# A change to a kernel

A Trainium2 kernel in raw Bass. Each change is traced through the code before it is run; then its result is given, and at the end why.

## The inputs

From the reference program:

~~~python
kernel_name = 'mk_cond_seq_d4_seqx_r4_a05c5b'
~~~

The reference program's inputs, by name, type and shape:

~~~text
x: float32 [4, 512, 512]
cond_2048: float32 [4, 512]
pos_BxS: int32 [4, 512]
mask_1x1xSxS_ff0: float32 [1, 1, 512, 512]
L0_cond_W_ada: float32 [1024, 512]
L0_cond_b_ada: float32 [1024]
L0_cond_Wq: float32 [512, 512]
L0_cond_Wkd: float32 [128, 512]
L0_cond_Wku: float32 [128, 128]
L0_cond_Wvu: float32 [128, 128]
L0_cond_Wo: float32 [512, 512]
L1_cond_ln1_w: float32 [512]
L1_cond_ln1_tw: float32 [512, 512]
L1_cond_ln2_w: float32 [512]
L1_cond_ln2_tw: float32 [512, 512]
L1_cond_Wq: float32 [512, 512]
L1_cond_Wk: float32 [64, 512]
L1_cond_Wv: float32 [64, 512]
L1_cond_Wo: float32 [512, 512]
L1_cond_Wg: float32 [2048, 512]
L1_cond_Wu: float32 [2048, 512]
L1_cond_Wd: float32 [512, 2048]
L2_cond_Wqkv: float32 [1536, 512]
L2_cond_q_bias: float32 [512]
L2_cond_v_bias: float32 [512]
L2_cond_scale_mul_log: float32 [1, 16, 1, 1]
L2_cond_Wproj: float32 [512, 512]
L2_cond_bproj: float32 [512]
L2_cond_Wada: float32 [3072, 512]
L2_cond_bada: float32 [3072]
L2_cond_Wfc1: float32 [2048, 512]
L2_cond_bfc1: float32 [2048]
L2_cond_Wfc2: float32 [512, 2048]
L2_cond_bfc2: float32 [512]
L3_cond_W1: float32 [8, 64, 256]
L3_cond_b1: float32 [8, 256]
L3_cond_W2: float32 [8, 256, 64]
L3_cond_b2: float32 [8, 64]
L3_cond_emb_W: float32 [512, 1024]
L3_cond_emb_b: float32 [1024]
L3_cond_ln_g: float32 [512]
L3_cond_ln_b: float32 [512]
L3_cond_out_W: float32 [512, 512]
L3_cond_out_b: float32 [512]
~~~

## The kernel

This version passes the check below. Parts that the changes do not touch are left out, as marked.

~~~python
from contextlib import ExitStack
from dataclasses import dataclass
import numpy as np
import concourse.bass as bass
from concourse import mybir
F32 = mybir.dt.float32
F32R = mybir.dt.float32r
I32 = mybir.dt.int32
ALU = mybir.AluOpType
ACT = mybir.ActivationFunctionType
AX_X = mybir.AxisListType.X
P = 128
B, T, D = 4, 512, 512
C = D // P
# ... lines 15 to 20 left out
NAMES = ("pe", "act", "dve", "pool")
class Step:
    n = {}
    def pe(self, k, e, b, at): pass
    def act(self, k, e, b, at): pass
    def dve(self, k, e, b, at): pass
    def pool(self, k, e, b, at): pass
def start_wait(k, e, at, *names, but={}):
    for name in names:
# ... lines 30 to 48 stand in the diff
        inc(e.tensor_scalar(ang, kk, k.freq[:, 0:1], None, ALU.mult))
        for src, parts, out in ((ang, (s.C1, s.C2, s.C3), k.work[:, 4, :]), (r, (s.C1, s.C2), k.work[:, 5, :])):
            inc(e.tensor_scalar(kk, src, 1 / (2 * np.pi), s.MAGIC, ALU.mult, ALU.add))
            inc(e.tensor_scalar(kk, kk, s.MAGIC, None, ALU.subtract))
# ... lines 53 to 76 stand in the diff
        s.i = {}
        for stage, b, name, kind, index in seq:
            s.orders[name].append((stage, b, kind, index))
            s.i[(stage.name, b, kind, index)] = (name, len(s.orders[name]))
        s.n = {n: len(order) for n, order in s.orders.items()}
    def waiter(s, k, at):
        past = dict.fromkeys(NAMES, 0)
        def after(name, b, kind, index):
            who, n = s.i[(name, b, kind, index)]
            if n <= past[who]:
                return []
            past[who] = n
            return [(k.done[who], at[who] + n)]
        return after
    def pe(s, k, e, b, at):
        start_wait(k, e, at, "act", "dve", "pool")
        after = s.waiter(k, at)
        for stage, batch, kind, index in s.orders["pe"]:
            stage.pe(k, e, batch, kind, index, after)
    def act(s, k, e, b, at):
        start_wait(k, e, at, "act", "dve", "pe", "pool")
        after = s.waiter(k, at)
        for stage, batch, kind, index in s.orders["act"]:
            stage.act(k, e, batch, kind, index, after)
    def dve(s, k, e, b, at):
        start_wait(k, e, at, "act", "dve", "pe", "pool")
        after = s.waiter(k, at)
        for stage, batch, kind, index in s.orders["dve"]:
            stage.dve(k, e, batch, kind, index, after)
    def pool(s, k, e, b, at):
        start_wait(k, e, at, "act", "dve", "pe", "pool")
        after = s.waiter(k, at)
# ... lines 109 to 116 stand in the diff
        squares = [("act", "square", c) for c in range(C)]
        scales = [("dve", "scale", c) for c in range(C)]
# ... lines 119 to 128 left out
    def reader(s, kind, index):
        return ("centre", C - 1) if kind == "mean" else ("log", 0)
    def pe(s, k, e, b, kind, i, after):
        bank = s.tab.claim(e, s, b, kind, i, after)
        for due in after(s.name, b, "xsum" if kind == "mean" else "vsum", 2):
            e.wait_ge(*due)
# ... lines 135 to 140 stand in the diff
                        e.wait_ge(*due)
# ... lines 142 to 155 left out
    def act(s, k, e, b, kind, c, after):
# ... lines 157 to 176 left out
        elif kind == "inverse":
            for due in after(s.name, b, "log", 0):
                e.wait_ge(*due)
            ins = e.activation(k.rstd, k.sd, ACT.Exp, scale=-0.5)
# ... lines 181 to 186 stand in the diff
                e.wait_ge(*due)
# ... lines 188 to 191 left out
    def dve(s, k, e, b, kind, c, after):
# ... lines 193 to 203 left out
        else:
            for due in after(s.name, b, "inverse", 0):
                e.wait_ge(*due)
            if s.rms:
                for key in s.h_free(b):
                    for due in after(*key):
# ... lines 210 to 215 stand in the diff
                                         op0=ALU.mult, op1=ALU.mult)
# ... lines 217 to 224 left out
class SideLinear:
    def __init__(s, name, groups):
        s.name, s.groups = name, groups
    def beats(s, b):
        return [[("pe", "mm", g), (group.by, "put", g)] for g, group in enumerate(s.groups)]
    def reader(s, kind, g):
        return ("put", g)
    def pe(s, k, e, b, kind, g, after):
        group = s.groups[g]
        bank = s.tab.claim(e, s, b, kind, g, after)
        if group.load and b == 0:
            e.wait_ge(*group.load)
        for columns, lhsT, rhs, start, stop, needs in group.mats(b):
            for key in needs:
                for due in after(*key):
                    e.wait_ge(*due)
            mm = e.matmul(bank[:, columns], lhsT, rhs, start=start, stop=stop)
        mm.then_inc(k.done["pe"], 1)
    def put_waits(s, e, b, g, after):
        for due in after(s.name, b, "mm", g):
            e.wait_ge(*due)
        for key in s.groups[g].free(b) if s.groups[g].free else ():
            for due in after(*key):
                e.wait_ge(*due)
    def act(s, k, e, b, kind, g, after):
        s.put_waits(e, b, g, after)
        s.groups[g].put(e, b, s.tab.at[(s.name, b, "mm", g)]).then_inc(k.done["act"], 1)
    def dve(s, k, e, b, kind, g, after):
# ... lines 253 to 259 stand in the diff
                for g in range(len(s.tiles(b)))]
    def reader(s, kind, g):
        return ("sin", g)
    def pe(s, k, e, b, kind, g, after):
# ... lines 264 to 269 stand in the diff
            e.wait_ge(*due)
# ... lines 271 to 286 stand in the diff
                e.wait_ge(*due)
# ... lines 288 to 291 left out
class SideQK:
    def __init__(s, name, z, ready):
        s.name, s.z, s.ready = name, z, ready
    def beats(s, b):
        tiles = [(w, c) for c in range(C) for w in range(2)]
# ... lines 297 to 300 left out
    def reader(s, kind, index):
        return ("guard", 0) if kind == "sum" else ("scale", index)
# ... lines 303 to 340 left out
            ins = e.tensor_scalar(k.sd, s.tab.at[(s.name, b, "sum", 1)], 1e-24, None, ALU.max)
# ... lines 342 to 352 left out
    def __init__(s, name, up, down, hide, y, b1, b2, loaded, x_ready, hide_free, y_free):
        s.name, s.up, s.down, s.hide, s.y, s.b1, s.b2 = name, up, down, hide, y, b1, b2
        s.loaded, s.x_ready, s.hide_free, s.y_free = loaded, x_ready, hide_free, y_free
# ... lines 356 to 364 left out
    def reader(s, kind, index):
        return ("gelu", index) if kind == "up" else ("put", index)
# ... lines 367 to 370 left out
        bank = s.tab.claim(e, s, b, kind, index, after)
# ... lines 372 to 408 left out
    def dve(s, k, e, b, kind, index, after):
        for due in after(s.name, b, "down", index):
            e.wait_ge(*due)
        for key in s.y_free(b):
            for due in after(*key):
                e.wait_ge(*due)
        e.tensor_scalar(s.y(b, index), s.tab.at[(s.name, b, "down", index)], s.b2[:, index:index + 1], None, ALU.add)\
            .then_inc(k.done["dve"], 1)
# ... lines 417 to 422 left out
        s.prob_fresh, s.turned_fresh = prob_fresh, turned_fresh
        s.k_loaded, s.biased = k_loaded, bias_loaded is not None
# ... lines 425 to 439 left out
        c, _, i, hl = s.units[u]
# ... lines 441 to 490 left out
    def reader(s, kind, u):
        return {"scores": (s.released, u), "turn": ("copy", u), "spread": ("divide", u), "values": ("out", u // 2)}[kind]
    def copy_waits(s, e, k, b, u, after):
        for due in after(s.name, b, "turn", u):
# ... lines 495 to 500 left out
        for key in s.turned_fresh if b == 0 else ():
# ... lines 502 to 504 left out
        _, ip, i, hl = s.units[u]
# ... lines 506 to 515 left out
        for key in s.prob_fresh if b == 0 else ():
# ... lines 517 to 571 left out
    tab.at, tab.before, read_by, sums, turns, sides = {}, {}, {}, {}, 0, 0
    for ops, side_banks in segments:
        for stage, b, name, kind, index in ops:
# ... lines 575 to 597 left out
    def claim(e, stage, b, kind, index, after):
        key = (stage.name, b, kind, index)
        if key in tab.before:
            for due in after(*tab.before[key]):
                e.wait_ge(*due)
        return tab.at[key]
    tab.claim = claim
    return Woven([op for ops, _ in segments for op in ops])
def fold(parts, *streams):
    behind = {}
    for first, last, beats in streams:
        for i, ops in enumerate(beats):
            behind.setdefault(first + (2 * i + 1) * (last - first) // (2 * len(beats)), []).extend(ops)
    return [op for i, ops in enumerate(parts) for op in ops + behind.get(i, [])]
def weave(tab, mains, sides, opening=(), closing=()):
# ... lines 613 to 623 left out
    for m, count in enumerate(per):
# ... lines 625 to 627 left out
    seen = [0] * (len(mains) + 1)
# ... lines 629 to 636 left out
    def turn(t, i):
        for h, b, u in units(t)[i:i + 1]:
            seq.append((h, b, "pe", "turn", u))
# ... lines 640 to 681 left out
    def __init__(s, name, h, high, low, ready, free):
        s.name, s.h, s.high, s.low, s.ready, s.free = name, h, high, low, ready, free
    def beats(s, b):
        return [[("act", "high", c), ("dve", "low", c)] for c in range(C)]
    def act(s, k, e, b, kind, c, after):
        for due in after(*s.ready(b, c)):
            e.wait_ge(*due)
        for key in s.free(b):
            for due in after(*key):
                e.wait_ge(*due)
        e.activation(s.high(b, c), s.h(b, c), ACT.Copy).then_inc(k.done["act"], 1)
    def dve(s, k, e, b, kind, c, after):
        for due in after(s.name, b, "high", c):
            e.wait_ge(*due)
        for key in s.free(b):
            for due in after(*key):
                e.wait_ge(*due)
        e.tensor_tensor(s.low(b, c), s.h(b, c), s.high(b, c).bitcast(F32), ALU.subtract).then_inc(k.done["dve"], 1)
# ... lines 700 to 702 left out
        s.name, s.gated, s.W, s.pieces, s.staged, s.loaded = name, gated, W, pieces, staged, loaded
# ... lines 704 to 708 left out
        s.steps = [(0, 0), (0, 1), (1, 0), (1, 1), (0, 2), (0, 3), (1, 2), (1, 3)] + \
# ... lines 710 to 736 left out
    def bank(s, kind, index):
        return s.ups * index[1] + index[2] if kind == "up" else 4 + index[1] % 2
    def reader(s, kind, index):
        if kind == "up":
            return ("gate" if s.gated and index[2] else "act", index[:2])
        return ("add", index)
    def pe(s, k, e, b, kind, index, after):
        bank = s.tab.claim(e, s, b, kind, index, after)
# ... lines 745 to 769 left out
        for key in [(s.name, b, "down", (st - 2, C - 1))] if st >= 2 else s.hidden_free:
# ... lines 771 to 793 left out
        if kind in ("high", "low"):
# ... lines 795 to 839 left out
def conditioned_stack(nc, a, out):
    ctx = ExitStack()
    with ctx:
        def sb(name, shape, dt=F32):
            return ctx.enter_context(nc.sbuf_tensor("sb_" + name, shape, dt))
        def sem(name):
            return ctx.enter_context(nc.semaphore(name))
        k = Kit()
        psum = ctx.enter_context(nc.psum_tensor("banks", [P, 8, 512], F32))
        k.bank = lambda i: psum[:, i, :]
        x = sb("x", [P, C, B, T])
        k.hN = sb("hN", [P, C, T])
# ... lines 852 to 854 left out
        k.ident = sb("ident", [P, P])
        k.ones = sb("ones", [P, P])
        k.strip = sb("strip", [P, 2, 32])
        k.freq = sb("freq", [P, 1])
        k.nmax = sb("nmax", [P, 2, 64])
# ... lines 860 to 866 stand in the diff
        cols = sb("cols", [P, 80])
        eps5 = sb("eps5", [P, 1])
        eps6 = sb("eps6", [P, 1])
        comb = sb("comb", [P, 6, C, B])
        def place(name, offset, shape, dt=F32):
            with ExitStack() as scope:
                if offset:
                    scope.enter_context(nc.sbuf_tensor(f"sb_{name}_offset", [P, offset], F32))
                return scope.enter_context(nc.sbuf_tensor("sb_" + name, shape, dt))
        W = place("W", 0, [P, 8192])
        k.bias = place("bias", 8192, [P, TT, T])
        k.Pr = place("Pr", 10240, [P, 6, T])
        k.R = place("R", 13312, [P, 2, 2, C, T])
        A = place("A", 21504, [P, 2, C, T])
        PT = place("PT", 30464, [P, 2, 4, TT, 2 * P])
        k.cosr = place("cos", 25600, [P, T])
        k.sinr = place("sin", 26112, [P, T])
        k.table = place("table", 26624, [P, 3, T])
# ... lines 885 to 891 stand in the diff
        pair_at = ((13312, 15360), (8192, 21504), (23552, 30464), (32512, 6144))
# ... lines 893 to 896 left out
        tiles = place("tiles", 37632, [P, 2, T])
# ... lines 898 to 910 left out
        low = lambda b, c: HL[b][:, c, :]
# ... lines 912 to 918 stand in the diff
        k.l_pos = sem("l_pos")
        l_vb = sem("l_vb")
        l_cs = sem("l_cs")
        l_wq1 = sem("l_wq1")
        l_k = sem("l_k")
        l_qk2, l_v2, l_wo2 = sem("l_qk2"), sem("l_v2"), sem("l_wo2")
        l_m = [sem(f"l_m{i}") for i in range(2)]
        s_zero = sem("s_zero")
        s_out = sem("s_out")
# ... lines 928 to 931 left out
        hN = lambda b, c: k.hN[:, c, :]
# ... lines 933 to 935 left out
        COLS = [("L1_cond_ln1_w", 4), ("L1_cond_ln2_w", 4), ("L2_cond_q_bias", 4), ("L2_cond_bproj", 4),
                ("L2_cond_bfc1", 16), ("L2_cond_bfc2", 4), ("L3_cond_b1", 16), ("L3_cond_b2", 4),
                ("L3_cond_ln_g", 4), ("L3_cond_ln_b", 4), ("L3_cond_out_b", 4)]
        col, o = {}, 0
# ... lines 940 to 942 left out
        MODB = [("L0_cond_b_ada", 0, 8), ("L2_cond_bada", 16, 24), ("L3_cond_emb_b", 40, 8)]
        def view(w, base, width, n=C):
            return w[:, base:base + n * width].rearrange("p (c m) -> p c m", c=n)
        wq0, wkd, wo0 = view(W, 0, D), view(W, 2048, P), view(W, 2560, D)
# ... lines 947 to 949 left out
        wv2 = [view(W, 2048, D, 2), view(W, 5120, D, 2)]
# ... lines 951 to 1032 stand in the diff
            return [(full, w[:, c, g * P:(g + 1) * P], src(c), c == 0, c == C - 1, needs(c)) for c in range(C)]
        def act_copy(dst, scale=1.0, bias=None):
# ... lines 1035 to 1044 left out
        LAST = 4 * NCH - 1
# ... lines 1046 to 1081 left out
        def post(n, w, gamma=None, free=None, load=None):
# ... lines 1083 to 1092 stand in the diff
                  free=lambda b: [("norm0", b, "var", 0)], load=load0)] + [
# ... lines 1094 to 1098 left out
            Group(lambda b: [(full, wku, latent, True, True, [("proj0", b, "put", 0)])], "act",
# ... lines 1100 to 1114 stand in the diff
                  free=qk_free("heads1"), load=(l_w[1], 48))] + [
            Group(lambda b, g=g: product(wq1, g, hsrc, scaled("norm1", b)), "act",
                  act_copy(lambda b, g=g: rq(b, g), 0.125), free=qk_free("heads1"), load=(l_wq1, 16)) for g in range(C)] + [
            Group(lambda b: [(slice(j * 64, (j + 1) * 64), k.hN[:, c, j * P:(j + 1) * P], wv1[:, c, :], c == 0, c == C - 1,
                              [("norm1", b, "scale", c)]) for j in range(TT) for c in range(C)], "dve",
# ... lines 1120 to 1126 stand in the diff
        post1 = post(1, wo1)
# ... lines 1128 to 1133 left out
        def among(*parts):
            placed = [((2 * i + 1) / (2 * len(part)), n, ops) for n, part in enumerate(parts)
                      for i, ops in enumerate(part)]
            return [ops for _, _, ops in sorted(placed, key=lambda entry: entry[:2])]
# ... lines 1138 to 1144 stand in the diff
            sides01.append(([] if m else pre(1, 0)) + pre(m + 1, 1) + among(late, pre(m + 1, 2), pre(m + 2, 0)) + [[]])
        def mlp_norm(n, A, Bias, before_h, before_t, spare=(), **more):
# ... lines 1147 to 1212 left out
        def among3(step):
# ... lines 1214 to 1220 stand in the diff
                l_m_at[layer].append(seen[n % 2])
# ... lines 1222 to 1226 left out
        def mlp(n, gated, W, staged, pieces, norm, pair, before, hbias=None, gamma=None):
# ... lines 1228 to 1242 left out
        tab = Kit()
        tab.units, tab.groups, tab.group_number = [], [], {}
# ... lines 1245 to 1247 left out
        attention01 = weave(tab, [(heads0, b) for b in range(B)] + [(heads1, b) for b in range(B)], sides01,
                            closing=[[], first[0], [], first[1], first[2], first[3]])
        qk = beats((qk2, 0))
        hidden1 = fold(parts[:start[LAST + 1]], (0, 3, beats((post1, 3))), (2, 3, mlp1.split(1)),
# ... lines 1252 to 1258 left out
        attention2 = weave(tab, [(heads2, b) for b in range(B)], sides2, opening=qk[7:],
                           closing=[[], first[0], [], first[1]])
        hidden2 = fold(parts, (0, 2, beats((pair2, 1))), (0, 4, beats((post2, 3))), (2, 3, mlp2.split(1)),
# ... lines 1262 to 1280 stand in the diff
                    continue
# ... lines 1282 to 1291 left out
                    body(0)
# ... lines 1293 to 1319 stand in the diff
                for c in range(C):
                    if c == C - 1:
                        e.wait_ge(l_k, 16 * (15 * b + 12))
                    for strip in range(4 if c < C - 1 else 3):
                        e.dma_start(k.R[32 * strip:32 * strip + 32, b % 2, 1, c, :], heads[32 * c:32 * c + 32, :])\
# ... lines 1325 to 1331 stand in the diff
                for q in range(4):
                    lanes, batch = slice(32 * q, 32 * q + 32), slice(32 * b, 32 * b + 32)
                    e.dma_start(k.cosr[lanes, :], k.table[batch, 0, :]).then_inc(l_cs, 16)
                    e.dma_start(k.sinr[lanes, :], k.table[batch, 1 if q % 2 else 2, :]).then_inc(l_cs, 16)
                if b == 0:
                    e.dma_start(wq1, rows("L1_cond_Wq")).then_inc(l_wq1, 16)
            for j in range(NCH):
# ... lines 1339 to 1343 left out
                for w, name in enumerate(("L1_cond_Wg", "L1_cond_Wu")):
                    e.dma_start(wup[:, :, w, :], rows(name)[:, :, j * HC:(j + 1) * HC]).then_inc(l_m[0], 16)
                if j:
                    done("mlp1", 0, "low", 2 * j - 1)
                e.dma_start(staged1[1][:].rearrange("p (t m) -> p t m", t=2),
                            rows("L1_cond_Wd")[:, 2 * j:2 * j + 2, :]).then_inc(l_m[1], 16)
# ... lines 1350 to 1355 left out
            e.dma_start(wq2, wqkv[:, :, 0:D]).then_inc(l_qk2, 16)
# ... lines 1357 to 1361 left out
            e.dma_start(k.bias[:], a["mask"].rearrange("(i p) t -> p i t", p=P)).then_inc(l_bias[1], 16)
            done(*mlp_up("mlp1", ended[3])[0])
            e.dma_start(wo2, rows("L2_cond_Wproj")).then_inc(l_wo2, 16)
            for j in range(NCH):
# ... lines 1366 to 1371 left out
                e.dma_start(staged2[j % 2][:, 0:C * HC].rearrange("p (c m) -> p c m", c=C),
                            rows("L2_cond_Wfc1")[:, :, j * HC:(j + 1) * HC]).then_inc(l_m[j % 2], 16)
                e.dma_start(staged2[j % 2][:, C * HC:C * HC + 2 * D].rearrange("p (t m) -> p t m", t=2),
                            rows("L2_cond_Wfc2")[:, 2 * j:2 * j + 2, :]).then_inc(l_m[j % 2], 16)
                if j == 3:
# ... lines 1377 to 1382 left out
                    e.dma_start(wout3[:], rows("L3_cond_out_W")).then_inc(l_w3, 16)
            for b in range(B):
                done("out3", b, "put", C - 1)
                e.dma_start(out[:, :, b, :], x[:, :, b, :]).then_inc(s_out, 16)
# ... lines 1387 to 1433 stand in the diff
    column = lambda v: np.ascontiguousarray(v.reshape(-1, P).T)
# ... lines 1435 to 1451 left out
def _constants():
    f = np.float32
    eye = np.eye(P, dtype=f)
# ... lines 1455 to 1457 left out
    for w in range(2):
# ... lines 1459 to 1464 stand in the diff
    f32 = (1.0 / f(10000.0) ** (np.arange(0, 32, 2, dtype=f) / f(32))).astype(f)
# ... lines 1466 to 1486 left out
~~~

## The check

Each version is built for the chip and then run in the instruction-level simulator with its race detector on. The run must end, and the outputs must be finite and agree with the reference within bounds. A version can fail by a data race, a semaphore race, a deadlock, NaN or inf, wrong values, a read of memory that it has not written, or a refusal by the build. The simulator fills memory that was never written with NaN and refuses most reads of bytes that still belong to an earlier tile.

## Change 1, to the kernel above

~~~diff
--- before.py
+++ after.py
@@ -30,19 +30,24 @@
         n = at[name] - but.get(name, 0)
         if n > 0:
             e.wait_ge(k.done[name], n)
-class Angles(Step):
-    n = {"dve": 15, "act": 2}
+class Angles:
     C1 = 6.28125
     C2 = float(np.float32(2 * np.pi - 6.28125))
     C3 = float(2 * np.pi - 6.28125 - float(np.float32(2 * np.pi - 6.28125)))
     MAGIC = 12582912.0
     TOP = 3.1415925
-    def dve(s, k, e, b, at):
-        done = [0]
+    name = "angles"
+    def dve(s, k, e, b, kind, index, after):
+        if kind == "negate":
+            for due in after(s.name, b, "sin", 0):
+                e.wait_ge(*due)
+            e.tensor_scalar(k.table[:, 2, :], k.table[:, 1, :], -1.0, None, ALU.mult).then_inc(k.done["dve"], 1)
+            return
+        steps = [0]
         def inc(ins):
-            done[0] += 1
-            ins.then_inc(k.done["dve"], 1)
-            e.wait_ge(k.done["dve"], at["dve"] + done[0])
+            steps[0] += 1
+            ins.then_inc(k.s_angle, 1)
+            e.wait_ge(k.s_angle, steps[0])
         e.wait_ge(k.l_pos, 16 * (B + 1))
         ang, kk, r = (k.work[:, i, :] for i in range(3))
         inc(e.tensor_copy(kk, k.pos))
@@ -53,24 +58,81 @@
             for part in parts:
                 inc(e.scalar_tensor_tensor(out=r, in0=kk, scalar=-part, in1=src, op0=ALU.mult, op1=ALU.add))
                 src = r
-            inc(e.tensor_scalar(out, r, s.TOP, -s.TOP, ALU.min, ALU.max))
             if len(parts) == 3:
+                inc(e.tensor_scalar(out, r, s.TOP, -s.TOP, ALU.min, ALU.max))
                 inc(e.tensor_scalar(r, r, float(np.pi / 2), None, ALU.add))
-        e.wait_ge(k.done["act"], at["act"] + 1)
-        inc(e.tensor_scalar(k.table[:, 2, :], k.table[:, 1, :], -1.0, None, ALU.mult))
-        assert done[0] == s.n["dve"], done
-    def act(s, k, e, b, at):
-        e.wait_ge(k.done["dve"], at["dve"] + s.n["dve"] - 1)
-        e.activation(k.table[:, 1, :], k.work[:, 4, :], ACT.Sin).then_inc(k.done["act"], 1)
-        e.activation(k.table[:, 0, :], k.work[:, 5, :], ACT.Sin).then_inc(k.done["act"], 1)
-class Ordered(Step):
-    def number(s, orders):
-        s.orders = orders
-        s.i = {op: (name, n + 1) for name, order in orders.items() for n, op in enumerate(order)}
-        s.n = {name: len(order) for name, order in orders.items()}
-    def wait(s, k, e, at, kind, index):
-        name, n = s.i[(kind, index)]
-        e.wait_ge(k.done[name], at[name] + n)
+        e.tensor_scalar(out, r, s.TOP, -s.TOP, ALU.min, ALU.max).then_inc(k.done["dve"], 1)
+    def act(s, k, e, b, kind, index, after):
+        for due in after(s.name, b, "reduce", 0):
+            e.wait_ge(*due)
+        src, out = (k.work[:, 4, :], k.table[:, 1, :]) if kind == "sin" else (k.work[:, 5, :], k.table[:, 0, :])
+        e.activation(out, src, ACT.Sin).then_inc(k.done["act"], 1)
+class Ada:
+    name = "ada"
+    def __init__(s, cond, w, loaded, rows, sel, mod, modb, plus, combs, first_loaded, cols_loaded, cond_loaded):
+        s.cond, s.w, s.loaded, s.rows, s.sel, s.mod, s.modb = cond, w, loaded, rows, sel, mod, modb
+        s.plus, s.combs = plus, combs
+        s.first_loaded, s.cols_loaded, s.cond_loaded = first_loaded, cols_loaded, cond_loaded
+    def block(s, j):
+        return [(s, 0, "pe", "block", j), (s, 0, "act", "row", j)]
+    def turn(s, j):
+        return [(s, 0, "pe", "turn", j), (s, 0, "dve", "mod", j)]
+    def reader(s, kind, j):
+        return ("row" if kind == "block" else "mod", j)
+    def pe(s, k, e, b, kind, j, after):
+        bank = s.tab.claim(e, s, b, kind, j, after)
+        if kind == "block":
+            if j == 0:
+                e.wait_ge(*s.first_loaded)
+                e.wait_ge(*s.cond_loaded)
+            if j == 4:
+                for due in after(s.name, b, "silu", 0):
+                    e.wait_ge(*due)
+            e.wait_ge(*s.loaded(j))
+            for c in range(C):
+                mm = e.matmul(bank[32 * c:32 * c + 32, :], s.cond[:, int(j >= 4), c, :], s.w(j)[:, c, :],
+                              start=True, stop=True)
+        else:
+            for due in after(s.name, b, "row", j):
+                e.wait_ge(*due)
+            for t in range(4):
+                mm = e.matmul(bank[:, B * t:B * t + B], s.rows[:, j % 2, t * P:(t + 1) * P], s.sel, start=True, stop=True)
+        mm.then_inc(k.done["pe"], 1)
+    def act(s, k, e, b, kind, j, after):
+        if kind == "silu":
+            e.wait_ge(*s.cond_loaded)
+            ins = e.activation(s.cond[:, 1, :, 0:B], s.cond[:, 0, :, 0:B], ACT.Silu)
+        elif kind == "row":
+            for due in after(s.name, b, "block", j):
+                e.wait_ge(*due)
+            if j >= 2:
+                for due in after(s.name, b, "turn", j - 2):
+                    e.wait_ge(*due)
+            ins = e.activation(s.rows[:, j % 2, :], s.tab.at[(s.name, b, "block", j)], ACT.Copy)
+        else:
+            e.wait_ge(*s.cols_loaded)
+            ins = e.activation(k.smul[:], k.smul[:], ACT.Exp)
+        ins.then_inc(k.done["act"], 1)
+    def dve(s, k, e, b, kind, j, after):
+        if kind == "mod":
+            for due in after(s.name, b, "turn", j):
+                e.wait_ge(*due)
+            if j == 0:
+                e.wait_ge(*s.first_loaded)
+            tiles = slice(4 * j, 4 * j + 4)
+            bank = s.tab.at[(s.name, b, "turn", j)][:, 0:4 * B].rearrange("p (t b) -> p t b", b=B)
+            ins = e.scalar_tensor_tensor(out=s.mod[:, tiles, :], in0=bank, scalar=s.plus[j],
+                                         in1=s.modb[:, tiles].unsqueeze(2).to_broadcast([P, 4, B]),
+                                         op0=ALU.add, op1=ALU.add)
+        else:
+            out, x, y, op, needs = s.combs[j]
+            if j == 0:
+                e.wait_ge(*s.cols_loaded)
+            for key in needs:
+                for due in after(s.name, b, *key):
+                    e.wait_ge(*due)
+            ins = e.tensor_tensor(out, x, y, op)
+        ins.then_inc(k.done["dve"], 1)
 class Woven(Step):
     def __init__(s, seq):
         s.orders = {n: [] for n in NAMES}
@@ -109,8 +171,10 @@
         for stage, batch, kind, index in s.orders["pool"]:
             stage.pool(k, e, batch, kind, index, after)
 class SideNorm:
-    def __init__(s, name, x, h, A, Bias, eps, x_ready, h_free, t_free, rms=False, extra=None, func=None, root=False):
-        s.h, s.func, s.root = h, func or ACT.Identity, root
+    def __init__(s, name, x, h, A, Bias, eps, x_ready, h_free, t_free, rms=False, extra=None, func=None, root=False,
+                 mod_ready=(), x_loaded=None):
+        s.x_loaded = x_loaded
+        s.h, s.func, s.root, s.mod_ready = h, func or ACT.Identity, root, mod_ready
         s.name, s.x, s.A, s.Bias, s.eps, s.rms, s.extra = name, x, A, Bias, eps, rms, extra
         s.x_ready, s.h_free, s.t_free = x_ready, h_free, t_free
     def beats(s, b):
@@ -135,6 +199,8 @@
         e.matmul(bank, k.ones[:], k.t1[:, 0, :], start=True, stop=True).then_inc(k.done["pe"], 1)
     def pool(s, k, e, b, kind, i, after):
         if kind == "xsum" and i < 2:
+            if s.x_loaded and i == 0:
+                e.wait_ge(*s.x_loaded(b))
             for c in (2 * i, 2 * i + 1):
                 for key in s.x_ready(b, c):
                     for due in after(*key):
@@ -181,6 +247,9 @@
         elif kind == "shift":
             for due in after(s.name, b, "scale", c):
                 e.wait_ge(*due)
+            for key in s.mod_ready:
+                for due in after(*key):
+                    e.wait_ge(*due)
             ins = e.activation(s.h(b, c), s.h(b, c), s.func, bias=s.Bias(b, c), scale=1.0)
         else:
             for due in after(s.name, b, "xsum", 1):
@@ -210,6 +279,9 @@
                         e.wait_ge(*due)
             else:
                 for due in after(s.name, b, "square", c):
+                    e.wait_ge(*due)
+            for key in s.mod_ready:
+                for due in after(*key):
                     e.wait_ge(*due)
             src = s.x(b, c) if s.rms else s.h(b, c)
             ins = e.scalar_tensor_tensor(out=s.h(b, c), in0=src, scalar=s.A(b, c), in1=k.rstd,
@@ -253,7 +325,7 @@
         s.put_waits(e, b, g, after)
         s.groups[g].put(e, b, s.tab.at[(s.name, b, "mm", g)]).then_inc(k.done["dve"], 1)
 class SideRope:
-    def __init__(s, name, tiles, ready, perm, tmp_free, loaded=None):
+    def __init__(s, name, tiles, ready, perm, tmp_free, loaded):
         s.name, s.tiles, s.ready, s.perm, s.tmp_free, s.loaded = name, tiles, ready, perm, tmp_free, loaded
     def beats(s, b):
         return [[("pe", "perm", g), ("dve", "sin", g), ("pool", "cos", g), ("pool", "add", g)]
@@ -264,6 +336,8 @@
         bank = s.tab.claim(e, s, b, kind, g, after)
         for due in after(*s.ready(b, g)):
             e.wait_ge(*due)
+        if g == 0 and b == 0:
+            e.wait_ge(*s.loaded(b))
         e.matmul(bank, s.perm, s.tiles(b)[g], start=True, stop=True).then_inc(k.done["pe"], 1)
     def dve(s, k, e, b, kind, g, after):
         for due in after(s.name, b, "perm", g):
@@ -271,16 +345,16 @@
         for key in [(s.name, b, "add", g - 2)] if g >= 2 else s.tmp_free(b):
             for due in after(*key):
                 e.wait_ge(*due)
-        if s.loaded and g == 0:
-            e.wait_ge(s.loaded, 16 * 8 * (b + 1))
+        if g == 0:
+            e.wait_ge(*s.loaded(b))
         e.tensor_tensor(k.ropet[:, g % 2, :], s.tab.at[(s.name, b, "perm", g)], k.sinr[:], ALU.mult).then_inc(k.done["dve"], 1)
     def pool(s, k, e, b, kind, g, after):
         z = s.tiles(b)[g]
         if kind == "cos":
             for due in after(s.name, b, "perm", g):
                 e.wait_ge(*due)
-            if s.loaded and g == 0:
-                e.wait_ge(s.loaded, 16 * 8 * (b + 1))
+            if g == 0:
+                e.wait_ge(*s.loaded(b))
             ins = e.tensor_tensor(z, z, k.cosr[:], ALU.mult)
         else:
             for due in after(s.name, b, "sin", g):
@@ -860,7 +934,6 @@
         k.sums = sb("sums", [P, 2, 64])
         k.rsum = sb("rsum", [P, 2, 64])
         k.smul = sb("smul", [P, C])
-        cond = sb("cond", [P, 2, C, B])
         ADA = 48
         mod = sb("mod", [P, ADA, B])
         modb = sb("modb", [P, ADA])
@@ -885,7 +958,10 @@
         k.ropet = place("ropet", 28160, [P, 2, T])
         perm = place("perm", 29184, [P, 2, P])
         V01 = place("V01", 29440, [P, 2, T])
-        k.WM = place("WM", 30464, [P, 2, 2048])
+        wada = [place(f"wada{i}", 30464 + 2048 * i, [P, C, D]) for i in range(3)]
+        ada_rows = place("ada_rows", 36608, [P, 2, D])
+        cond = place("cond", 37632, [P, 2, C, 32])
+        sel = place("sel", 37888, [P, B])
         V2 = [place(f"V2{i}", o, [P, TT, D]) for i, o in enumerate((25600, 28416))]
         vbias = place("vbias", 27648, [P, T])
         k.spread = place("spread", 28160, [P, 2, P])
@@ -912,7 +988,10 @@
         k.work = A[:, :, :, :].rearrange("p v c t -> p (v c) t")
         k.pos = k.work[:, 6, :].bitcast(I32)
         k.done = {n: sem(n + "_done") for n in NAMES}
-        l_x, l_const, l_cond = sem("l_x"), sem("l_const"), sem("l_cond")
+        l_x = [sem(f"l_x{b}") for b in range(B)]
+        l_first, l_rope, l_cols, l_cond = sem("l_first"), sem("l_rope"), sem("l_cols"), sem("l_cond")
+        l_ada = [sem(f"l_ada{i}") for i in range(3)]
+        k.s_angle, l_wo0 = sem("s_angle"), sem("l_wo0")
         l_w = [sem(f"l_w{i}") for i in range(2)]
         l_w3 = sem("l_w3")
         l_bias = [sem(f"l_bias{i}") for i in range(2)]
@@ -951,82 +1030,21 @@
         def rows(name):
             return a[name].rearrange("(c p) m -> p c m", p=P)
         hsrc = lambda c: k.hN[:, c, :]
-        ADA_BLOCKS = ADA * P // D
-        class Ada(Ordered):
-            def __init__(s):
-                pe, act = [], [("silu", 0)]
-                for j in range(ADA_BLOCKS + 1):
-                    if j < ADA_BLOCKS:
-                        pe.append(("block", j))
-                        act.append(("row", j))
-                    if j >= 1:
-                        pe.append(("turn", j - 1))
-                act.append(("scales", 0))
-                s.number({"pe": pe, "act": act, "dve": [("eps", 0), ("eps", 1)]})
-            def pe(s, k, e, b, at):
-                e.wait_ge(l_cond, 16)
-                for kind, j in s.orders["pe"]:
-                    if kind == "block":
-                        if j == 4:
-                            s.wait(k, e, at, "silu", 0)
-                        if j >= 2:
-                            s.wait(k, e, at, "row", j - 2)
-                        e.wait_ge(l_m[j % 2], 16 * (j // 2 + 1))
-                        w = k.WM[:, j % 2, 0:C * D].rearrange("p (c m) -> p c m", c=C)
-                        for c in range(C):
-                            mm = e.matmul(k.bank(1 + j % 2)[0:B, :], cond[:, int(j >= 4), c, :], w[:, c, :],
-                                          start=c == 0, stop=c == C - 1)
-                    else:
-                        if j == 0:
-                            e.wait_ge(l_const, 16 * n_const)
-                        s.wait(k, e, at, "row", j)
-                        for t in range(4):
-                            mm = e.transpose(k.bank(0)[:, B * (4 * j + t):B * (4 * j + t + 1)],
-                                             k.hN[0:B, j % C, t * P:(t + 1) * P], k.ident[0:B, 0:B])
-                    mm.then_inc(k.done["pe"], 1)
-            def act(s, k, e, b, at):
-                e.wait_ge(l_cond, 16)
-                for kind, j in s.orders["act"]:
-                    if kind == "silu":
-                        ins = e.activation(cond[:, 1, :, :], cond[:, 0, :, :], ACT.Silu)
-                    elif kind == "row":
-                        s.wait(k, e, at, "block", j)
-                        if j >= C:
-                            s.wait(k, e, at, "turn", j - C)
-                        ins = e.activation(k.hN[0:B, j % C, :], k.bank(1 + j % 2)[0:B, :], ACT.Copy)
-                    else:
-                        e.wait_ge(l_const, 16 * n_const)
-                        ins = e.activation(k.smul[:], k.smul[:], ACT.Exp)
-                    ins.then_inc(k.done["act"], 1)
-            def dve(s, k, e, b, at):
-                e.memset(eps5[:], 1e-5).then_inc(k.done["dve"], 1)
-                e.memset(eps6[:], 1e-6).then_inc(k.done["dve"], 1)
-        ada = Ada()
-        class Mods(Step):
-            n = {"dve": 13}
-            def dve(s, k, e, b, at):
-                done = [0]
-                def inc(ins):
-                    done[0] += 1
-                    ins.then_inc(k.done["dve"], 1)
-                    e.wait_ge(k.done["dve"], at["dve"] + done[0])
-                def wide(ap):
-                    return ap.unsqueeze(2).to_broadcast([P, C, B])
-                start_wait(k, e, at, "pe", "dve", "act")
-                e.wait_ge(l_const, 16 * n_const)
-                inc(e.tensor_copy(mod[:].rearrange("p t b -> p (t b)"), k.bank(0)[:, 0:ADA * B]))
-                inc(e.tensor_tensor(mod[:], mod[:], modb[:].unsqueeze(2).to_broadcast([P, ADA, B]), ALU.add))
-                for t0, n in ((0, 4), (8, 8), (24, 8), (40, 4)):
-                    m = mod[:, t0:t0 + n, :]
-                    inc(e.tensor_scalar(m, m, 1.0, None, ALU.add))
-                inc(e.tensor_tensor(comb[:, 0], mod[:, 8:12, :], wide(col["L1_cond_ln1_w"]), ALU.mult))
-                inc(e.tensor_tensor(comb[:, 1], mod[:, 12:16, :], wide(col["L1_cond_ln2_w"]), ALU.mult))
-                inc(e.tensor_tensor(comb[:, 2], mod[:, 20:24, :], wide(col["L2_cond_bfc2"]), ALU.mult))
-                inc(e.tensor_tensor(comb[:, 5], mod[:, 16:20, :], wide(col["L2_cond_bproj"]), ALU.mult))
-                inc(e.tensor_tensor(comb[:, 3], mod[:, 40:44, :], wide(col["L3_cond_ln_g"]), ALU.mult))
-                inc(e.tensor_tensor(comb[:, 4], mod[:, 40:44, :], wide(col["L3_cond_ln_b"]), ALU.mult))
-                inc(e.tensor_tensor(comb[:, 4], comb[:, 4], mod[:, 44:48, :], ALU.add))
-                assert done[0] == s.n["dve"], done
+        def wide(name):
+            return col[name].unsqueeze(2).to_broadcast([P, C, B])
+        combs = [(comb[:, 0], mod[:, 8:12, :], wide("L1_cond_ln1_w"), ALU.mult, [("mod", 2)]),
+                 (comb[:, 1], mod[:, 12:16, :], wide("L1_cond_ln2_w"), ALU.mult, [("mod", 3)]),
+                 (comb[:, 2], mod[:, 20:24, :], wide("L2_cond_bfc2"), ALU.mult, [("mod", 5)]),
+                 (comb[:, 5], mod[:, 16:20, :], wide("L2_cond_bproj"), ALU.mult, [("mod", 4)]),
+                 (comb[:, 3], mod[:, 40:44, :], wide("L3_cond_ln_g"), ALU.mult, [("mod", 10)]),
+                 (comb[:, 4], mod[:, 40:44, :], wide("L3_cond_ln_b"), ALU.mult, [("mod", 10)]),
+                 (comb[:, 4], comb[:, 4], mod[:, 44:48, :], ALU.add, [("comb", 5), ("mod", 11)])]
+        n_cols = len(COLS) + 2
+        BLOCKS = ADA * P // D
+        ada = Ada(cond, lambda j: wada[j % 3], lambda j: (l_ada[j % 3], 16 * (j // 3 + 1)), ada_rows, sel[:], mod, modb,
+                  [float(j in (0, 2, 3, 6, 7, 10)) for j in range(BLOCKS)], combs, (l_first, 16 * 6),
+                  (l_cols, 16 * n_cols), (l_cond, 16))
+        angles = Angles()
         full, inv_root = slice(0, T), float(1 / np.sqrt(np.float32(32)))
         latent = k.t1[:, 3, :]
         def product(w, g, src, needs):
@@ -1083,10 +1101,11 @@
             return SideLinear(f"post{n}", [
                 Group(lambda b, g=g: product(w, g, lambda c: attended(b, c), divided(f"heads{n}", b)), "dve",
                       residual_put(g, gamma), load=load, free=free and (lambda b, g=g: free(b, g))) for g in range(C)])
-        load0 = (l_w[0], 80)
+        load0 = (l_w[0], 64)
         norm0 = SideNorm("norm0", k.xs, hN, modc(0), modc(4), eps5[:, 0:1], lambda b, c: [],
                          lambda b: [("proj0", b - 1, "mm", 5)] if b else [],
-                         lambda b: [("proj0", b - 1, "mm", 6)] if b else [])
+                         lambda b: [("proj0", b - 1, "mm", 6)] if b else [],
+                         mod_ready=[("ada", 0, "mod", 0), ("ada", 0, "mod", 1)], x_loaded=lambda b: (l_x[b], 16))
         v0 = lambda b: V01[:, b % 2, :]
         proj0 = SideLinear("proj0", [
             Group(lambda b: product(wkd, 0, hsrc, shifted("norm0", b)), "act", act_copy(lambda b: latent),
@@ -1100,15 +1119,16 @@
                   act_copy(lambda b: rk(b, C - 1)), free=qk_free("heads0"))])
         rope0 = SideRope("rope0", lambda b: [rk(b, C - 1)] + [rq(b, c) for c in range(C)],
                          lambda b, g: ("proj0", b, "put", g or 6), perm[:, 0, :],
-                         lambda b: [("rope0", b - 1, "add", 4)] if b else [])
+                         lambda b: [("rope0", b - 1, "add", 4)] if b else [], loaded=lambda b: (l_rope, 16 * 3))
         heads0 = Heads("heads0", 16, PT, rq, rk, lambda b, j, h: v0(b)[:, j * P + 32 * h:j * P + 32 * h + 32], attended,
                        lambda c, hl: c, l_bias[0], lambda i: i + 1, lambda b, c: ("rope0", b, "add", 1 + c),
                        lambda b, c: ("rope0", b, "add", 0), lambda b: ("proj0", b, "put", 5), out_free("heads0"),
-                       k_loaded=lambda b: (l_k, 16 * 15 * (b + 1)))
-        post0 = post(0, wo0)
+                       k_loaded=lambda b: (l_k, 16 * 15 * (b + 1)), turned_fresh=[("ada", 0, "turn", BLOCKS - 1)])
+        post0 = post(0, wo0, load=(l_wo0, 16))
         norm1 = SideNorm("norm1", k.xs, hN, combc(0), None, eps6[:, 0:1], lambda b, c: [("post0", b, "put", c)],
                          lambda b: [("proj1", b - 1, "mm", 5) if b else ("proj0", B - 1, "mm", 5)],
-                         lambda b: [("norm1", b - 1, "inverse", 0)] if b else [("proj0", B - 1, "mm", 6)], rms=True)
+                         lambda b: [("norm1", b - 1, "inverse", 0)] if b else [("proj0", B - 1, "mm", 6)], rms=True,
+                         mod_ready=[("ada", 0, "comb", len(combs) - 1)])
         v1 = lambda b: V01[:, b % 2, 0:TT * 64]
         proj1 = SideLinear("proj1", [
             Group(lambda b: product(wk1, 0, hsrc, scaled("norm1", b)), "act", act_copy(lambda b: rk(b, 0)),
@@ -1120,7 +1140,7 @@
                   lambda e, b, bank: e.tensor_copy(v1(b), bank[:, 0:TT * 64]), free=v_free("heads1"))])
         rope1 = SideRope("rope1", lambda b: [rk(b, 0)] + [rq(b, c) for c in range(C)],
                          lambda b, g: ("proj1", b, "put", g), perm[:, 1, :],
-                         lambda b: [("rope1", b - 1, "add", 4) if b else ("rope0", B - 1, "add", 4)], loaded=l_cs)
+                         lambda b: [("rope1", b - 1, "add", 4) if b else ("rope0", B - 1, "add", 4)], loaded=lambda b: (l_cs, 16 * 8 * (b + 1)))
         heads1 = Heads("heads1", 8, PT, rq, lambda b, c: rk(b, 0), lambda b, j, h: v1(b)[:, j * 64:(j + 1) * 64], attended,
                        lambda c, hl: 0, None, lambda i: TT, lambda b, c: ("rope1", b, "add", 1 + c),
                        lambda b, c: ("rope1", b, "add", 0), lambda b: ("proj1", b, "put", 5), out_free("heads1"))
@@ -1138,7 +1158,13 @@
         def pre(m, *which):
             stages, b = pres[m] if m < 2 * B else ((), 0)
             return beats(*[(stages[i], b) for i in which if stages])
-        lead = sum(pre(0, 0, 1, 2), [])
+        start = pre(0, 0, 1, 2)
+        blocks = [ada.block(0), ada.block(1) + ada.turn(0), ada.turn(1)] + \
+            [ada.block(j) + (ada.turn(j - 1) if j > 2 else []) for j in range(2, BLOCKS)] + [ada.turn(BLOCKS - 1)]
+        lead = [(ada, 0, "act", "silu", 0), (angles, 0, "dve", "reduce", 0), (angles, 0, "act", "sin", 0),
+                (angles, 0, "act", "cos", 0), (angles, 0, "dve", "negate", 0)] + start[0] + sum(blocks[:3], []) + \
+            fold(start[1:], (0, len(start) - 1, blocks[3:])) + [(ada, 0, "act", "scales", 0)] + \
+            [(ada, 0, "dve", "comb", i) for i in range(len(combs))]
         sides01 = []
         for m in range(2 * B - 1):
             late = beats(posts[m - 1]) if m else []
@@ -1214,7 +1240,7 @@
             parts = [beats((stage, step - late)) if 0 <= step - late < B else []
                      for late, stage in enumerate((experts, norm3, out3))]
             return sum(among(*parts), [])
-        l_m_at, seen = {1: [], 2: []}, [16 * 6, 16 * 6]
+        l_m_at, seen = {1: [], 2: []}, [0, 0]
         for layer, loads in ((1, [2, 1] * NCH), (2, [2] * NCH)):
             for n, m in enumerate(loads):
                 seen[n % 2] += 16 * m
@@ -1262,19 +1288,17 @@
                        (start[1], start[3], beats((norm2b, 2), (pair2, 2))),
                        (start[3], start[5], beats((norm2b, 3), (pair2, 3))))
         last3 = sum([among3(step) for step in range(B + 2)], [])
-        whole = seated(k, tab, [(lead, (7, 6, 5, 4)), (attention01, (7,)), (hidden1, (7, 6)), (attention2, (7,)),
+        whole = seated(k, tab, [(lead, (7, 6, 5, 4, 3, 2, 1, 0)), (attention01, (7,)), (hidden1, (7, 6)), (attention2, (7,)),
                                 (hidden2, (7, 6, 3, 2)), (last3, range(8))])
-        phases = [([ada, Angles(), Mods()], False), ([whole], False)]
+        phases = [([whole], False)]
         starts, total = [], dict.fromkeys(NAMES, 0)
         for stages, looped in phases:
             starts.append(dict(total))
             for n in NAMES:
                 total[n] += (B if looped else 1) * sum(st.n.get(n, 0) for st in stages)
         starts.append(dict(total))
-        L0P = 1
         PICK = {"pe": lambda st: st.pe, "act": lambda st: st.act, "dve": lambda st: st.dve,
                 "pool": lambda st: st.pool}
-        n_const = 6 + len(COLS) + len(MODB) + 1
         def engine(e, name, first, last):
             for (stages, looped), start in list(zip(phases, starts))[first:last]:
                 if not any(st.n.get(name, 0) or st.n == {} for st in stages):
@@ -1293,27 +1317,21 @@
         block = ctx.enter_context(nc.Block())
         @block.sync
         def _(e):
-            e.dma_start(cond[:, 0, :, :], a["condT"].rearrange("(c p) b -> p c b", p=P)).then_inc(l_cond, 16)
-            blocks = [("L0_cond_W_ada", 2), ("L1_cond_ln1_tw", 1), ("L1_cond_ln2_tw", 1), ("L2_cond_Wada", 6),
-                      ("L3_cond_emb_W", 2)]
-            n = 0
-            for name, count in blocks:
-                for j in range(count):
-                    if n >= 2:
-                        e.wait_ge(k.done["pe"], ada.i[("block", n - 2)][1])
-                    e.dma_start(k.WM[:, n % 2, 0:C * D].rearrange("p (c m) -> p c m", c=C),
-                                rows(name)[:, :, j * D:(j + 1) * D]).then_inc(l_m[n % 2], 16)
-                    n += 1
-                    if n == 1:
-                        for c in range(C):
-                            e.dma_start(x[:, c, :, :], a["x"][c * P:(c + 1) * P]).then_inc(l_x, 16)
-            def wait_phase(p):
-                for name in NAMES:
-                    if starts[p][name]:
-                        e.wait_ge(k.done[name], starts[p][name])
             def done(*key):
                 name, n = whole.i[key]
-                e.wait_ge(k.done[name], starts[L0P][name] + n)
+                e.wait_ge(k.done[name], n)
+            e.wait_ge(s_zero, 4)
+            e.dma_start(cond[:, 0, :, 0:B], a["condT"].rearrange("(c p) b -> p c b", p=P)).then_inc(l_cond, 16)
+            blocks = [(name, j) for name, count in
+                      (("L0_cond_W_ada", 2), ("L1_cond_ln1_tw", 1), ("L1_cond_ln2_tw", 1), ("L2_cond_Wada", 6),
+                       ("L3_cond_emb_W", 2)) for j in range(count)]
+            xrows = a["x"].rearrange("(c p) b t -> p c b t", p=P)
+            for n, (name, j) in enumerate(blocks):
+                if n >= 3:
+                    done("ada", 0, "block", n - 3)
+                e.dma_start(wada[n % 3][:], rows(name)[:, :, j * D:(j + 1) * D]).then_inc(l_ada[n % 3], 16)
+                for b in {0: (0,), 4: (1,), 8: (2, 3)}.get(n, ()):
+                    e.dma_start(x[:, :, b, :], xrows[:, :, b, :]).then_inc(l_x[b], 16)
             for b in range(B):
                 done("rope0", b, "add", 0)
                 heads = k.R[:, b % 2, 1, C - 1, :]
@@ -1325,7 +1343,7 @@
                             .then_inc(l_k, 16)
             for b in range(B):
                 if b == 0:
-                    wait_phase(L0P)
+                    done("angles", 0, "negate", 0)
                     done("rope0", B - 1, "add", 4)
                 else:
                     done("rope1", b - 1, "add", 4)
@@ -1387,47 +1405,45 @@
             e.wait_ge(s_out, 16 * B)
         @block.gpsimd
         def _(e):
-            e.dma_start(k.ident[:], a["ident"]).then_inc(l_const, 16)
-            e.dma_start(k.ones[:], a["ones"]).then_inc(l_const, 16)
-            e.dma_start(k.strip[:], a["strip"].rearrange("w p m -> p w m")).then_inc(l_const, 16)
-            e.dma_start(perm[:], a["perm"].rearrange("w p m -> p w m")).then_inc(l_const, 16)
-            e.dma_start(k.cosr[:], a["cos0"]).then_inc(l_const, 16)
-            e.dma_start(k.sinr[:], a["sin0"]).then_inc(l_const, 16)
             e.dma_start(k.freq[:], a["freq"]).then_inc(k.l_pos, 16)
             for b in range(B):
                 e.dma_start(k.pos[32 * b:32 * b + 32, :], a["pos"][b].partition_broadcast(32)).then_inc(k.l_pos, 16)
-            for name, _ in COLS:
-                e.dma_start(col[name], a[name]).then_inc(l_const, 16)
-            e.dma_start(k.smul[:], a["L2_cond_scale_mul_log"]).then_inc(l_const, 16)
-            e.memset(modb[:], 0.0).then_inc(s_zero, 1)
-            e.wait_ge(s_zero, 1)
+            e.dma_start(k.ident[:], a["ident"]).then_inc(l_first, 16)
+            e.dma_start(k.ones[:], a["ones"]).then_inc(l_first, 16)
+            e.dma_start(sel[:], a["sel"]).then_inc(l_first, 16)
+            e.wait_ge(s_zero, 4)
             for name, t0, n in MODB:
-                e.dma_start(modb[:, t0:t0 + n], a[name]).then_inc(l_const, 16)
-            e.dma_start(k.bias[:], a["mask0"].rearrange("(i p) t -> p i t", p=P)).then_inc(l_bias[0], 16)
-            for dst, name in ((wq0, "L0_cond_Wq"), (wkd, "L0_cond_Wkd"), (wo0, "L0_cond_Wo")):
-                e.dma_start(dst, rows(name)).then_inc(l_w[0], 16)
+                e.dma_start(modb[:, t0:t0 + n], a[name]).then_inc(l_first, 16)
+            e.dma_start(wkd, rows("L0_cond_Wkd")).then_inc(l_w[0], 16)
+            e.dma_start(wq0, rows("L0_cond_Wq")).then_inc(l_w[0], 16)
             e.dma_start(wku, a["L0_cond_Wku"]).then_inc(l_w[0], 16)
             e.dma_start(wvu, a["L0_cond_Wvu"]).then_inc(l_w[0], 16)
+            e.dma_start(perm[:], a["perm"].rearrange("w p m -> p w m")).then_inc(l_rope, 16)
+            e.dma_start(k.cosr[:], a["cos0"]).then_inc(l_rope, 16)
+            e.dma_start(k.sinr[:], a["sin0"]).then_inc(l_rope, 16)
+            e.dma_start(k.bias[:], a["mask0"].rearrange("(i p) t -> p i t", p=P)).then_inc(l_bias[0], 16)
+            for name, _ in COLS:
+                e.dma_start(col[name], a[name]).then_inc(l_cols, 16)
+            e.dma_start(k.smul[:], a["L2_cond_scale_mul_log"]).then_inc(l_cols, 16)
+            e.dma_start(k.strip[:], a["strip"].rearrange("w p m -> p w m")).then_inc(l_cols, 16)
+            e.dma_start(wo0, rows("L0_cond_Wo")).then_inc(l_wo0, 16)
             for dst, name in ((wk1, "L1_cond_Wk"), (wv1, "L1_cond_Wv"), (wo1, "L1_cond_Wo")):
                 e.dma_start(dst, rows(name)).then_inc(l_w[1], 16)
-            e.wait_ge(l_x, 16 * C)
             engine(e, "pool", 0, len(phases))
         @block.tensor
         def _(e):
-            engine(e, "pe", 0, 1)
-            e.wait_ge(l_x, 16 * C)
-            e.wait_ge(l_const, 16 * n_const)
-            engine(e, "pe", 1, len(phases))
+            engine(e, "pe", 0, len(phases))
         @block.vector
         def _(e):
-            engine(e, "dve", 0, 1)
-            e.wait_ge(l_x, 16 * C)
-            engine(e, "dve", 1, len(phases))
+            e.memset(eps5[:], 1e-5).then_inc(s_zero, 1)
+            e.memset(eps6[:], 1e-6).then_inc(s_zero, 1)
+            e.memset(cond[:], 0.0).then_inc(s_zero, 1)
+            e.memset(modb[:], 0.0).then_inc(s_zero, 1)
+            engine(e, "dve", 0, len(phases))
         @block.scalar
         def _(e):
-            engine(e, "act", 0, 1)
-            e.wait_ge(l_x, 16 * C)
-            engine(e, "act", 1, len(phases))
+            e.wait_ge(s_zero, 4)
+            engine(e, "act", 0, len(phases))
 def _layout(inputs):
     g = {n: np.asarray(v) for n, v in inputs.items()}
     T_ = lambda w: np.ascontiguousarray(w.T)
@@ -1459,6 +1475,7 @@
         o["strip"][w, :, 4 * w:4 * w + 4] = np.kron(np.eye(4), np.ones((32, 1)))
         for c in range(4):
             o["spread"][w, 32 * c + 4 * w:32 * c + 4 * w + 4] = np.kron(np.eye(4), np.ones((1, 32)))
+    o["sel"] = np.concatenate([np.eye(32, B, dtype=f)] * 4)
     o["perm"] = np.stack([np.kron(np.eye(P // d), np.roll(np.eye(d), d // 2, axis=0)).astype(f)
                           for d in (32, 64)])
     row = np.arange(P)
~~~

### Trace

1. The diff in order.
- `Angles`: one counted `reduce` (inner chain on new `k.s_angle`), then `sin`, `cos`, `negate`.
- `Ordered` goes. A new `Ada` has `block`, `row`, `turn`, `mod`, `silu`, `scales`, `comb`.
- `SideNorm`: `mod_ready` before `shift` and `scale`, `x_loaded` on pool `xsum` 0.
- `SideRope`: `loaded(b)` on PE, DVE and pool.
- Placement: `WM` goes; `wada` 30464/32512/34560, `ada_rows` 36608, `cond` 37632, `sel` 37888.
- Semaphores: `l_x[b]`, `l_first`, `l_rope`, `l_cols`, `l_ada[3]`, `l_wo0`; `load0` 80 to 64; `l_m` base 96 to 0.
- `lead` is rebuilt over eight banks and phases become one.
- Queues: sync loads cond, ada weights and x; gpsimd is reordered; vector does four memsets; `sel` is a new constant.

2. Angles. `reduce` waits `l_pos` at 16*(4+1)=80; one freq and four pos DMAs give 80. Each `inc` waits for its own count on `s_angle`. The first source, with three parts, clamps to work 4 and then adds pi/2 to `r`. The second, with two parts, leaves the loop with `r` written and waited for. The clamp after the loop writes work 5 with `done["dve"]` +1, which matches one entry in the order. Is work 4 ready for `sin`? Its write was waited for on `s_angle` before the counted instruction, so act's wait on DVE 1 covers it. Act order is silu 1, sin 2, cos 3. `negate` waits for act 2, which is the writer of `table[:, 1]`.

3. Who orders `table[:, 0]` before sync copies it? Sync waits for `done("angles", 0, "negate", 0)` and `rope0` add 4 of batch 3. That add follows a perm on PE, which waits for proj0 puts; those on act have counts above 3. The cos write is therefore complete.

4. Space overlays. Three `wada` of 2048 words end at 36608, rows end at 37632, cond is 2*4*32=256 words ending at 37888, and sel takes 4 words. These ranges are disjoint. Does `PT`, starting at 30464, overwrite them too early? Copies at b == 0 walk `s.turned_fresh`, now `("ada", 0, "turn", BLOCKS - 1)`. Turn 11 is the last PE reader of rows and sel, and all blocks precede it on PE. Every act row precedes it through the row waits. The overlay closes there.

5. Work buffers against attention output in `A`: act reads work 4 and 5 in its second and third counted instructions. Any writer of `attended` depends on projections and norms whose act counts come later, and DVE's own reads precede in completed, waited steps. No open write remains.

6. Zeroing. Vector gives `s_zero` four increments, and sync, gpsimd and scalar all wait for 4. DMA of cond columns 0:4 follows the memset. PE waits for `l_cond`, whose DMA was issued after the memset, and for `silu` at j=4. Columns 4..31 are zero in both halves. modb is zeroed before its three DMAs, and DVE waits `l_first` before mod 0. eps reads on act follow `s_zero`.

7. Load counts. `l_first`: ident, ones, sel, three modb = 6, and 96 is waited. `l_cols`: 11 columns, smul, strip = 13 = `len(COLS) + 2`. `l_rope`: perm, cos, sin = 48. `l_w[0]`: wkd, wq0, wku, wvu = 64. wo0 has its own 16. All are waits for totals, so shared semaphores with several DMAs in flight, which the Trainium skill's DMA page warns about at intermediate values, are not used at such values here.

8. `l_ada`: n=0,1,2 go out freely. n=3 waits for block 0, uses slot 0 and brings 32; block 3 waits 16*(1+1)=32. n=11 waits for block 8, slot 2, value 64. Block 8 had waited for 48, so no two DMAs on a slot's semaphore are in flight together. x batch 0 goes after n=0, batch 1 after n=4, batches 2 and 3 after n=8, each with its own semaphore.

9. Ada matmuls. Block: lhsT `[128,32]`, rhs `[128,512]`, output partitions 32c..32c+31, one full bank. Does `start=True` four times in one bank erase results? The Trainium skill's PSUM page says the zero region is the written quadrants, and clearing affects bits, not data; each output has its own quadrant. Offsets 0/32/64/96 are legal column tiles. The last matmul carries the increment, and matmuls complete in order.
Turn: lhsT rows `[128,128]`, rhs sel `[128,4]`, output columns 4t..4t+3. sel row 32c+b selects b, so the four chunk sums are added. Starts clear only bits, and nothing accumulates later.

10. Mod: bank viewed (t b) is added to `plus[j]` and modb. Old ranges with +1 were tiles 0-3, 8-15, 24-31, 40-43, that is j 0,2,3,6,7,10, as in the list. One input is PSUM, which VectorE permits. comb 6 waits comb 5 (its own input) and mod 11; the others wait for their mod. These are waits on the DVE's own count, and a semaphore is one of the cures that the VectorE page gives for a same-engine read after a write.

11. Lead order. Blocks list: block 0; block 1 and turn 0; turn 1; block 2; block 3 and turn 2; through block 11 and turn 10; turn 11. Row 2 waits for turn 0 and row 11 for turn 9, both earlier. mod 0 and 1 precede the rest of norm0. Fold positions are (2i+1)*L//(2n), below L, so nothing is dropped. No engine waits for something behind itself.

12. Does `start[0]`, placed before block 0, hold a PE mean that reads `k.ones` before `l_first`? The `beats` body is left out. The mean waits for `xsum` 2, and a first beat with only pool sums would be harmless. This stays open.

13. Banks. Ada claims through `s.tab.claim` with readers `row` and `mod`. Banks 3..0 now pass from lead to attention; the seating body is left out, as is whether it treats kind `turn` by name. The claim itself waits for the recorded reader.

14. Norm and rope. x is waited for by pool `xsum` 0; `xsum` 1 follows on pool and other readers follow the mean. rope0 PE waits 48. rope1 PE at b=0 waits `l_cs` 128, whose DMAs wait for `negate` and rope0 add 4 of batch 3, so no cycle. norm1 waits comb 6. Later readers of strip and smul follow norm1, which is behind the waits on `l_cols`.

15. `l_m`: no ada DMAs use it now, so base 0 fits. `start` is reused as a name; whether it is assigned again before `start[LAST + 1]` is left out. `k.WM` has no printed reader left.

16. No fault is established. The riskiest new access is the `PT` copy over `wada`, rows and sel, closed by `turned_fresh=[("ada", 0, "turn", BLOCKS - 1)]`. The residual risk is the early use of ones and the seating of `turn`. The forecast is that the version passes.

Verdict before the run: it passes the check (chance of passing: 75 in 100).

### Result

The version passed the check.

## Why change 1 passed

A near version failed with a semaphore race:

~~~text
SemaphoreRace: PE (I-871) waits for semaphore $116 l_w0 >= 64, which can be met by Pool (I-301) (incremented it to 16), Pool (I-302) (incremented it to 32), Pool (I-303) (incremented it to 48), Pool (I-304) (incremented it to 64) and also by Pool (I-302) (incremented it to 32), Pool (I-303) (incremented it to 48), Pool (I-304) (incremented it to 64), Pool (I-322) (incremented it to 80): on hardware the wait may pass after either.
~~~

From that version to this one:

~~~diff
--- before.py
+++ after.py
@@ -992,5 +992,5 @@
         l_first, l_rope, l_cols, l_cond = sem("l_first"), sem("l_rope"), sem("l_cols"), sem("l_cond")
         l_ada = [sem(f"l_ada{i}") for i in range(3)]
-        k.s_angle = sem("s_angle")
+        k.s_angle, l_wo0 = sem("s_angle"), sem("l_wo0")
         l_w = [sem(f"l_w{i}") for i in range(2)]
         l_w3 = sem("l_w3")
@@ -1125,5 +1125,5 @@
                        lambda b, c: ("rope0", b, "add", 0), lambda b: ("proj0", b, "put", 5), out_free("heads0"),
                        k_loaded=lambda b: (l_k, 16 * 15 * (b + 1)), turned_fresh=[("ada", 0, "turn", BLOCKS - 1)])
-        post0 = post(0, wo0, load=(l_w[0], 80))
+        post0 = post(0, wo0, load=(l_wo0, 16))
         norm1 = SideNorm("norm1", k.xs, hN, combc(0), None, eps6[:, 0:1], lambda b, c: [("post0", b, "put", c)],
                          lambda b: [("proj1", b - 1, "mm", 5) if b else ("proj0", B - 1, "mm", 5)],
@@ -1427,5 +1427,5 @@
             e.dma_start(k.smul[:], a["L2_cond_scale_mul_log"]).then_inc(l_cols, 16)
             e.dma_start(k.strip[:], a["strip"].rearrange("w p m -> p w m")).then_inc(l_cols, 16)
-            e.dma_start(wo0, rows("L0_cond_Wo")).then_inc(l_w[0], 16)
+            e.dma_start(wo0, rows("L0_cond_Wo")).then_inc(l_wo0, 16)
             for dst, name in ((wk1, "L1_cond_Wk"), (wv1, "L1_cond_Wv"), (wo1, "L1_cond_Wo")):
                 e.dma_start(dst, rows(name)).then_inc(l_w[1], 16)
~~~

The easiest place to break was the wait for the first layer's weights. The change lowers `load0` to `(l_w[0], 64)`, and exactly four DMAs now increment `l_w[0]`: `wkd`, `wq0`, `wku` and `wvu`. The value 64 is therefore the total, and reaching it means all four have landed. `wo0` counts on its own semaphore, in `e.dma_start(wo0, rows("L0_cond_Wo")).then_inc(l_wo0, 16)`, and `post0` waits for it with `load=(l_wo0, 16)`.

The near version put `wo0` on `l_w[0]` as a fifth DMA while a PE wait still asked for 64. Its message names `l_w0 >= 64`, met either by I-301 to I-304 or by I-302, I-303, I-304 and I-322. I-322 is likely the `wo0` load, since the differing lines move only that DMA; the message does not name its buffer. In the second set I-301, likely `wkd`, has not finished, so a matmul could read weights not yet landed.

The deciding rule comes from the message, and the Trainium skill's DMA page supports it: DMAs need not complete in the order of their queue, and in-flight DMAs sharing a semaphore can fill one another's count. The kernel before this change had all five loads on `l_w[0]` but waited for 80, their total, which protected it.

The trace in hindsight. The forecast was right. Step 7 decided it: it counts four loads for 64, says `wo0` "has its own 16", and notes that the waits are for totals. Recounted, 4*16=64, 6*16=96, 13*16=208 for `l_cols` and 3*16=48 all hold. Step 12's doubt about `k.ones` before `l_first`, step 13's about seating kind `turn`, and step 15's about `start` rested on left-out lines; the pass settles them for the simulator only, and the chip was not run. Step 16 ranked the `PT` overlay as riskiest, while the near version's fault lay in the split semaphore of step 7.

To carry over. When a load total is split so that some work can start earlier, check that every wait counts all DMAs on that semaphore except those ordered after the wait or after the increments it counts, and give a later load that is ordered after neither its own semaphore.
